# A change to a kernel

A Trainium2 kernel in raw Bass. Each change is traced through the code before it is run; then its result is given, and at the end why.

## The inputs

The reference program's inputs, by name, type and shape:

~~~text
L0_attn_x: float32 [8, 512, 128]
L0_attn_qkv_w: float32 [384, 128]
L0_attn_out_w: float32 [128, 128]
L0_attn_hex_w: float32 [6, 128]
L0_attn_hamming_lambda_logit: float32 []
L0_attn_q6_w: float32 [6, 128]
L0_attn_transforms: float32 [7, 6, 6]
L0_attn_transform_weights: float32 [16, 7]
L0_attn_scale_logit: float32 []
L0_attn_sips_alpha: float32 [1]
L0_attn_sips_beta: float32 [1]
L0_ffn_W_r: float32 [128, 128]
L0_ffn_W_k: float32 [128, 128]
L0_ffn_W_v: float32 [128, 128]
L0_ffn_mu_r: float32 [128]
L0_ffn_mu_k: float32 [128]
~~~

## The kernel

This version passes the check below. Parts that the changes do not touch are left out, as marked.

~~~python
from contextlib import ExitStack
import concourse.bass as bass
from concourse import mybir
from concourse.alu_op_type import AluOpType as ALU
ACT = mybir.ActivationFunctionType
AX = mybir.AxisListType
F32 = mybir.dt.float32
BF16 = mybir.dt.bfloat16
DVE0_ONES = 1
DVE0_BETA = 7
DVE0_WEIGHTS = 11
DVE0_TWMAX = 13
DVE0_TW = 19
DVE0_TWT = 20
DVE0_LATTICE = 21
DVE0_ABS = 22
DVE0_SHIFT = 31
DVE0_END = 38
P = 128
LEVELS = 3
LN_EPS = 1e-5
TEMP = 0.5
QUADS = 4
PAIRS_PER_QUAD = 5
PAIRS = QUADS * PAIRS_PER_QUAD
LAST_OF_GROUP = [1, 1, 3, 3, 4]
PAIR_BUFFERS = 10
PSUM_PAIRS = 3
BIAS_LAG = 1
EXP_LAG = 2
VALUES_LAG = 6
Q, K, J, G = range(4)
PREP_UNITS = {0: ["xT"], 2: ["q"], 3: ["k"], 4: ["F"], 7: ["G"], 9: ["v"]}
POST_UNITS = {1: ["oT0"], 6: ["oT1"], 8: ["aT"], 10: ["y"], 14: ["x1T"], 16: ["kk"], 17: ["rr"], 18: ["kv"]}
ACT_UNITS = {"xT", "q", "k", "F", "kk", "rr"}
def period_uses(post, prep):
    uses = []
    for t in range(PAIRS):
        uses += PREP_UNITS.get(t, []) if prep else []
        uses += POST_UNITS.get(t, []) if post else []
    return uses
class Side:
    def __init__(self, batches):
        self.last = batches - 1
        self.prologue = self.first = period_uses(False, True)
        self.steady = period_uses(True, True)
        self.end = self.epilogue = period_uses(True, False)
    def uses(self, b):
        if not isinstance(b, int):
            return self.steady
        return {-1: self.prologue, 0: self.first, self.last: self.end,
                self.last + 1: self.epilogue}.get(b, self.steady)
    @staticmethod
    def of(uses, act):
        return sum((u in ACT_UNITS) == act for u in uses)
    def start(self, b, act):
        if isinstance(b, int) and b < 1:
            return 0 if b < 0 else self.of(self.prologue, act)
        if isinstance(b, int) and b > self.last:
            return self.start(self.last, act) + self.of(self.end, act)
        return (b - 1) * self.of(self.steady, act) + self.of(self.prologue + self.first, act)
    def through(self, b, use):
        act = use in ACT_UNITS
        uses = self.uses(b)
        return self.start(b, act) + self.of(uses[:uses.index(use) + 1], act)
    def before(self, b, use):
        n = self.uses(b).index(use)
        if n:
            last = self.uses(b)[n - 1]
            return last in ACT_UNITS, self.through(b, last)
        if isinstance(b, int) and b < 0:
            return None
        last = (self.uses(b - 1) if isinstance(b, int) else self.steady)[-1]
        assert last not in ACT_UNITS
        return False, self.start(b, False)
def build(nc, x, qkv_w, out_w, hex_w, lam_logit, q6_w, transforms, transform_weights, scale_logit,
          alpha, beta, w_r, w_k, w_v, mu_r, mu_k, out):
    B, T, D = x.shape
    H, NT = transform_weights.shape
    NB = hex_w.shape[0]
    HD = D // H
    JB = T // P
    assert D == P and H == 4 * QUADS and JB == 4 and B % 2 == 0
    QK_ROWS = LEVELS * LEVELS * HD
    LAT_ROWS = LEVELS * LEVELS * NB
    SHIFT_ROW = 2 * LAT_ROWS
    BIAS_ROWS = SHIFT_ROW + LEVELS
    HEX_J, HEX_I = 32, 96
    NP = HD * 2
    side_units = Side(B)
    with ExitStack() as ctx:
        def sb(name, shape, dt=F32):
            return ctx.enter_context(nc.sbuf_tensor(name, shape, dt))
        def sem(name):
            return ctx.enter_context(nc.semaphore(name))
        raw = ctx.enter_context(nc.psum_tensor("raw", [P, PSUM_PAIRS, 1024], F32))
        side_bank = ctx.enter_context(nc.psum_tensor("side_bank", [P, 512], F32))
        sums = ctx.enter_context(nc.psum_tensor("sums", [P, 512], F32))
        ident = sb("ident", [P, P])
# ... lines 100 to 102 left out
        woT = sb("woT", [P, P])
        w_r_mix = [sb(f"w_r_mix{n}", [P, P]) for n in range(2)]
        w_k_mix = [sb(f"w_k_mix{n}", [P, P]) for n in range(2)]
        w_vT = sb("w_vT", [P, P])
# ... lines 107 to 124 left out
        minus_half = sb("minus_half", [P, JB])
# ... lines 126 to 142 left out
        x_res = sb("x_res", [P, JB, D])
        sums_sb = sb("sums_sb", [P, 2, T])
        den_inv = sb("den_inv", [P, 2, JB, H // 2])
        attnT = sb("attnT", [P, T])
        res = sb("res", [P, JB, D])
        bn = sb("bn", [P, JB, 6])
        mean_var = sb("mean_var", [P, JB, 2])
        var_eps = sb("var_eps", [P, JB])
        rstd = sb("rstd", [P, JB])
        x1 = sb("x1", [P, JB, D])
        attn = x1
        x1T = sb("x1T", [P, 1 + T])
        gated = sb("gated", [P, JB, D])
        k_act = sb("k_act", [P, T])
        r_tanh = sb("r_tanh", [P, JB, D])
        final = sb("final", [P, JB, D])
        scratch = nc.dram_tensor("scratch", [3, LEVELS, P, T], BF16, kind="Internal").ap()
        lattice_i = nc.dram_tensor("lattice_i", [LEVELS, NB * H, T], BF16, kind="Internal").ap()
        hamming_i = nc.dram_tensor("hamming_i", [LEVELS, NB, T], BF16, kind="Internal").ap()
        ones_dram = nc.dram_tensor("ones_dram", [H, LEVELS * T], BF16, kind="Internal").ap()
# ... lines 163 to 175 left out
        scores_done = sem("scores_done")
        exp_done = sem("exp_done")
        mask_done = sem("mask_done")
        pv_done = sem("pv_done")
        sums_read = sem("sums_read")
        dve_unit = sem("dve_unit")
        act_unit = sem("act_unit")
        dve_freed = sem("dve_freed")
        act_freed = sem("act_freed")
        x_in = sem("x_in")
        j_ready = sem("j_ready")
        hi_done, mid_done = sem("hi_done"), sem("mid_done")
        rest_done, lo_done = sem("rest_done"), sem("lo_done")
        SCR_DMAS = [1, 1, 1, 2]
        scr_in = [sem(f"scratch_in{n}") for n in range(4)]
        STACK_DMAS = [1, LEVELS, 2, 1 + LEVELS]
        stack_in = [sem(f"stack_in{n}") for n in range(4)]
        first_qk, first_g, second_in = sem("first_qk_in"), sem("first_g_in"), sem("second_in")
        xres_in = sem("xres_in")
        den_done, attn_done = sem("den_done"), sem("attn_done")
        res_done = sem("res_done")
        bn_done, aggr_done = sem("bn_done"), sem("aggr_done")
        eps_done, rstd_done = sem("eps_done"), sem("rstd_done")
        centred = sem("centred")
        norm_done = sem("norm_done")
        kact_done = sem("kact_done")
        gate_done = sem("gate_done")
        stored = sem("stored")
        passed = sem("passed")
        block = ctx.enter_context(nc.Block())
        def side_place(b, use):
            if isinstance(b, int) and b < 0 and use in ("q", "k"):
                u = "qk".index(use)
                return raw[:, 2, 512 * u:512 * (u + 1)]
            return side_bank[:]
        def pair_units(t):
            quad, p = divmod(t, PAIRS_PER_QUAD)
            if p < 2:
                return [[(4 * quad + r, 0, 0, T)] for r in (2 * p, 2 * p + 1)]
            if p < 4:
                return [[(4 * quad + r, 1, 0, 3 * P), (4 * quad + r, 3, 3 * P, P)] for r in (2 * p - 4, 2 * p - 3)]
            return [[(4 * quad + r, 2, (r % 2) * 2 * P, 2 * P) for r in (2 * u, 2 * u + 1)] for u in range(2)]
        def last_of_group(t):
            quad, p = divmod(t, PAIRS_PER_QUAD)
            return quad * PAIRS_PER_QUAD + LAST_OF_GROUP[p]
        def pair_probs(t):
            return probs[:, t % PAIR_BUFFERS]
        def lagged(b, t, lag):
            return (b, t - lag) if t >= lag else (b - 1, t - lag + PAIRS)
        def stand_alone(eng):
            eng.sem_inc(passed, 1)
        @block.sync
        def _(sp):
# ... lines 229 to 231 left out
            for at, w in ((0, q6_w), (HEX_J, hex_w)):
                sp.dma_start(w_nat[at:at + LEVELS * NB, 7, :],
                             w.unsqueeze(0).broadcast_to([LEVELS, NB, D])).then_inc(s_wf, 16)
            sp.dma_start(w_nat[HEX_I:HEX_I + NB, 7, :], hex_w).then_inc(s_wf, 16)
            sp.dma_start(scal[:, 3:4], beta.partition_broadcast(P)).then_inc(s_beta, 16)
# ... lines 237 to 250 left out
            def to_dram(kind):
                done = scr_in[kind]
                if kind == G:
                    sp.dma_start(lattice_i.rearrange("l p i -> p l i"), parts[0:NB * H, G]).then_inc(done, 16)
                    sp.dma_start(hamming_i.rearrange("l p i -> p l i"),
                                 parts[HEX_I:HEX_I + NB, G]).then_inc(done, 16)
                else:
                    sp.dma_start(scratch[kind].rearrange("l p i -> p l i"), parts[:, kind]).then_inc(done, 16)
            def load_stack(kind, par, ready, heads=(0, H)):
                first, n = heads[0] * T, (heads[1] - heads[0]) * T
                if kind == Q:
                    src = scratch[Q].rearrange("l (d h) i -> (l d) (h i)", h=H)[:, first:first + n]
                    sp.dma_start(q_stack[par][:, first:first + n],
                                 src.unsqueeze(0).broadcast_to([LEVELS, LEVELS * HD, n])).then_inc(ready, 16)
                for level in range(LEVELS):
                    r, ham = level * LEVELS * HD, LAT_ROWS + level * LEVELS * NB
                    if kind == K:
                        src = scratch[K, level].rearrange("(d h) i -> d (h i)", h=H)[:, first:first + n]
                        sp.dma_start(k_stack[par][r:r + LEVELS * HD, first:first + n],
                                     src.unsqueeze(0).broadcast_to([LEVELS, HD, n])).then_inc(ready, 16)
                    if kind == G:
                        src = hamming_i.rearrange("l e i -> (l e) i").unsqueeze(1)
                        sp.dma_start(i_stack[par][ham:ham + LEVELS * NB, first:first + n].rearrange(
                                         "e (h i) -> e h i", i=T),
                                     src.broadcast_to([LEVELS * NB, n // T, T])).then_inc(ready, 16)
                if kind == J:
                    for at, row in ((0, 0), (LAT_ROWS, HEX_J)):
                        sp.dma_start(j_stack[par][at:at + LAT_ROWS, :],
                                     scratch[J][:, row:row + LEVELS * NB, :]).then_inc(ready, 16)
                if kind == G:
                    src = lattice_i.rearrange("l (e h) i -> (l e) (h i)", h=H)[:, first:first + n]
                    sp.dma_start(i_stack[par][0:LAT_ROWS, first:first + n],
                                 src.unsqueeze(0).broadcast_to([LEVELS, LEVELS * NB, n])).then_inc(ready, 16)
            def stacks(n, par):
                for kind in (Q, K, J, G):
                    sp.wait_ge(lo_done, 4 * n + kind + 1)
                    stand_alone(sp)
                    sp.wait_ge(stack_in[kind], 16 * STACK_DMAS[kind] * n)
                    to_dram(kind)
                if not (isinstance(n, int) and n < 2):
                    sp.wait_ge(raw_ready, PAIRS * (n - 1))
                    stand_alone(sp)
                    sp.wait_ge(bias_ready, PAIRS * (n - 1))
                for kind in (Q, K, J, G):
                    sp.wait_ge(scr_in[kind], 16 * SCR_DMAS[kind] * (n + 1))
                    load_stack(kind, par, stack_in[kind])
# ... lines 297 to 306 left out
                sp.wait_ge(scr_in[J], 16)
                load_stack(J, 0, stack_in[J])
                sp.wait_ge(scr_in[G], 16 * SCR_DMAS[G])
                load_stack(G, 0, first_g, (0, 4))
                sp.wait_ge(s_consts, 1)
                for n in range(2):
                    sp.dma_start(j_stack[n][SHIFT_ROW:BIAS_ROWS, :], shift_row).then_inc(s_const_rows, 16)
                for kind in (Q, K, G):
                    load_stack(kind, 0, second_in, (4, 8))
                for kind in (Q, K, G):
                    load_stack(kind, 0, stack_in[kind], (8, H))
            def period(b, par, post, prep):
                if post:
                    sp.wait_ge(dve_freed, side_units.start(b, False))
                    stand_alone(sp)
                    sp.dma_start(x_res[:], x[b - 1].rearrange("(n p) c -> p n c", p=P)).then_inc(xres_in, 16)
                if prep:
                    stacks(b + 1, 1 - par)
                if post:
                    store(b - 1)
            def store(n):
                sp.wait_ge(norm_done, 2 * (n + 1))
                stand_alone(sp)
                sp.dma_start(out[n].rearrange("(n p) c -> p n c", p=P), final[:]).then_inc(stored, 16)
                sp.wait_ge(stored, 16 * (n + 1))
                stand_alone(sp)
            first_stacks()
            period(0, 0, False, True)
            with sp.Fori(1, B - 2, 2) as i:
                period(i, 1, True, True)
                period(i + 1, 0, True, True)
            period(B - 1, 1, True, False)
            sp.wait_ge(dve_freed, side_units.start(B - 1, False) + side_units.of(side_units.end, False))
            sp.dma_start(x_res[:], x[B - 1].rearrange("(n p) c -> p n c", p=P)).then_inc(xres_in, 16)
            store(B - 1)
        @block.tensor
        def _(pe):
            def mm(o, lhsT, rhs, start=True, stop=True, **kw):
                return nc.tensor.matmul(o, lhsT, rhs, start=start, stop=stop, **kw)
            def scores(b, par, t):
                first = isinstance(b, int) and b == 0
                if first and t == 0:
                    pe.wait_ge(first_qk, 16 * (1 + LEVELS))
                elif first and t == PAIRS_PER_QUAD:
                    pe.wait_ge(second_in, 16 * (1 + LEVELS + 1 + LEVELS))
                elif t == (2 * PAIRS_PER_QUAD if first else 0):
                    pe.wait_ge(stack_in[Q], 16 * STACK_DMAS[Q] * (b + 1))
                    pe.wait_ge(stack_in[K], 16 * STACK_DMAS[K] * (b + 1))
                if first and t < PSUM_PAIRS:
                    pe.wait_ge(s_dve0, DVE0_END if t else DVE0_WEIGHTS)
                else:
                    before = t - PSUM_PAIRS if t >= PSUM_PAIRS else \
                        max(o for o in range(PAIRS) if o % PSUM_PAIRS == t) - PAIRS
                    pe.wait_ge(scores_done, PAIRS * b + before + 1)
                for u, bank in enumerate(pair_units(t)):
                    for h, jb, at, n in bank:
# ... lines 363 to 366 left out
            def biases(b, par, t):
                first = isinstance(b, int) and b == 0
                if t == 0:
                    pe.wait_ge(stack_in[J], 16 * STACK_DMAS[J] * (b + 1))
                if first and t == 0:
                    pe.wait_ge(first_g, 16 * (1 + LEVELS))
                    pe.wait_ge(s_const_rows, 16 * 4)
                elif t == (2 * PAIRS_PER_QUAD if first else 0):
                    pe.wait_ge(stack_in[G], 16 * STACK_DMAS[G] * (b + 1))
                pe.wait_ge(tanh_done, PAIRS * b + t + 1)
                for u, bank in enumerate(pair_units(t)):
                    for h, jb, at, n in bank:
                        last = mm(raw[:, t % PSUM_PAIRS, 512 * u + at:512 * u + at + n],
                                  j_stack[par][:, jb * P:(jb + 1) * P],
                                  i_stack[par][:, h * T + jb * P:(h + 1) * T])
                last.then_inc(bias_ready, 1)
            def weighted(b, par, t):
                quad, p = divmod(t, PAIRS_PER_QUAD)
                k, s = divmod(quad, 2)
                pe.wait_ge(mask_done, PAIRS * b + last_of_group(t) + 1)
                if t == 0:
                    pe.wait_ge(mid_done, 4 * (b + 1))
                if t == PAIRS // 2 or (t == 0 and not (isinstance(b, int) and b == 0)):
                    pe.wait_ge(sums_read, 2 * b + k)
                first_pair = last_of_group(t) - (1 if p < 4 else 0)
                def head(r, a, z):
                    return pair_probs(first_pair + (r // 2 if p < 4 else 0))[:, r % 2 if p < 4 else r // 2, a:z]
                jb, first, cols_of = [
                    (0, 0, lambda r: head(r, 0, T // 2)), (0, T // 2, lambda r: head(r, T // 2, T)),
                    (1, P, lambda r: head(r, 0, 3 * P)), (3, 3 * P, lambda r: head(r, 3 * P, T)),
                    (2, 2 * P, lambda r: head(r, (r % 2) * 2 * P, (r % 2 + 1) * 2 * P))][p]
                for r in range(4):
                    rhs = cols_of(r)
                    last = mm(sums[32 * r:32 * r + 32, first:first + rhs.shape[-1]],
                              values[par][:, jb, 4 * quad + r, :], rhs, start=(s == 0 and p == 0),
                              stop=(s == 1 and p == PAIRS_PER_QUAD - 1), skip_group_check=True)
                last.then_inc(pv_done, 1)
            def four(o, lhsT, rhs):
                for n in range(JB):
                    last = mm(o[:, n * P:(n + 1) * P], lhsT[:, n * P:(n + 1) * P], rhs)
                return last
            def four_transposes(o, src):
                for n in range(JB):
                    last = nc.tensor.transpose(o[:, n * P:(n + 1) * P], src(n), ident[:])
                return last
            def side(b, use):
                nx, pv = b + 1, b - 1
                o = side_place(b, use)
                before = side_units.before(b, use)
                if use == "F" and isinstance(b, int) and b < 0:
                    pe.wait_ge(act_freed, side_units.through(b, "xT"))
                elif before:
                    pe.wait_ge(act_freed if before[0] else dve_freed, before[1])
                done = act_unit if use in ACT_UNITS else dve_unit
                if use == "xT":
                    pe.wait_ge(x_in, 16 * (nx + 1))
                    last = four_transposes(o, lambda n: x_nat[:, n, :])
                elif use in ("q", "k"):
                    pe.wait_ge(act_freed, side_units.through(b, "xT"))
                    last = mm(o, wqT[:] if use == "q" else wkT[:], xT[:])
                elif use == "F":
                    last = mm(o, w_fT[:], xT[:])
                elif use == "v":
                    last = four(o, xT, wvT[:])
                elif use == "G":
                    pe.wait_ge(act_freed, side_units.through(b, "F"))
                    last = mm(o, lat_map[:], feats[:])
                elif use in ("oT0", "oT1"):
                    k = int(use[-1])
                    pe.wait_ge(sums_read, 2 * pv + 1 + k)
                    last = four_transposes(o, lambda n: sums_sb[:, k, n * P:(n + 1) * P])
                elif use == "aT":
                    pe.wait_ge(dve_freed, side_units.through(b, "oT1"))
                    last = four_transposes(o, lambda n: attn[:, n, :])
                elif use == "y":
                    pe.wait_ge(dve_freed, side_units.through(b, "aT"))
                    last = four(o, attnT, woT[:])
                elif use == "x1T":
                    pe.wait_ge(norm_done, 2 * pv + 1)
                    last = four_transposes(o, lambda n: x1[:, n, :])
                elif use == "kk":
                    pe.wait_ge(dve_freed, side_units.through(b, "x1T"))
                    mm(o, w_k_mix[0][:], x1T[:, 1:1 + T], stop=False)
                    last = mm(o, w_k_mix[1][:], x1T[:, 0:T], start=False)
                elif use == "rr":
                    pe.wait_ge(dve_freed, side_units.through(b, "x1T"))
                    for n in range(JB):
                        mm(o[:, n * P:(n + 1) * P], x1T[:, 1 + n * P:1 + (n + 1) * P], w_r_mix[0][:], stop=False)
                        last = mm(o[:, n * P:(n + 1) * P], x1T[:, n * P:(n + 1) * P], w_r_mix[1][:], start=False)
                elif use == "kv":
                    pe.wait_ge(kact_done, pv + 1)
                    last = four(o, k_act, w_vT[:])
                last.then_inc(done, 1)
            def period(b, par, post, prep):
                for t in range(PAIRS):
                    def ahead():
                        if t + 1 < PAIRS:
                            scores(b, par, t + 1)
                        elif prep:
                            scores(b + 1, 1 - par, 0)
                    def lag(stage, lag):
                        if t >= lag or post:
                            batch, pair = lagged(b, t, lag)
                            stage(batch, par if t >= lag else 1 - par, pair)
                    lag(biases, BIAS_LAG)
                    for use in (PREP_UNITS.get(t, []) if prep else []) + (POST_UNITS.get(t, []) if post else []):
                        side(b, use)
                    lag(weighted, VALUES_LAG)
                    ahead()
            def transposed(out, names):
                for n, src in enumerate(names):
                    last = nc.tensor.transpose(out[:, n * P:(n + 1) * P], src, ident[:])
                return last
# ... lines 480 to 482 left out
            pe.wait_ge(s_wf, 16 * 3)
            transposed(raw[:, 0], [w_nat[:, n, :] for n in (0, 1, 7, 2)]).then_inc(s_wT, 1)
            pe.wait_ge(s_dve0, DVE0_WEIGHTS)
            for use in ("q", "k", "F"):
                side(-1, use)
            pe.wait_ge(s_dve0, DVE0_TW)
            nc.tensor.transpose(raw[0:NT, 1, 0:H], tw[:], ident[0:H, 0:H]).then_inc(s_twT, 1)
            pe.wait_ge(s_dve0, DVE0_TWT)
            for e in range(NB):
                last = mm(raw[0:NB, 1, 512 + e * H:512 + (e + 1) * H],
                          tr_sb[:].rearrange("t (d e) -> t d e", e=NB)[:, :, e], twT[:])
            last.then_inc(s_lat, 1)
            pe.wait_ge(s_dve0, DVE0_LATTICE)
            side(-1, "G")
            pe.wait_ge(s_dve0, DVE0_ABS)
            mm(raw[:, 1, 0:H], ones[0:NB, 0:P], lat_abs[:]).then_inc(s_bound, 1)
            side(-1, "v")
            scores(0, 0, 0)
            pe.wait_ge(s_w_late, 16 * 6)
            pe.wait_ge(s_zero, 2)
            transposed(raw[:, 2], [wo_perm] + [w_nat[:, n, :] for n in (4, 5, 6)]).then_inc(s_wT, 1)
            period(0, 0, False, True)
            with pe.Fori(1, B - 2, 2) as i:
                period(i, 1, True, True)
                period(i + 1, 0, True, True)
            period(B - 1, 1, True, False)
            for t in range(PAIRS - BIAS_LAG, PAIRS):
                biases(B - 1, 1, t)
            for t in range(PAIRS - VALUES_LAG, PAIRS):
                weighted(B - 1, 1, t)
            for t in sorted(POST_UNITS):
                for use in POST_UNITS[t]:
                    side(B, use)
        @block.scalar
        def _(act):
            def tanh(b, t):
                act.wait_ge(raw_ready, PAIRS * b + t + 1)
                if not (isinstance(b, int) and b == 0 and t < PAIR_BUFFERS):
                    act.wait_ge(pv_done, PAIRS * b + last_of_group(t) - PAIR_BUFFERS + 1)
                nc.scalar.activation(pair_probs(t), raw[:, t % PSUM_PAIRS, :].rearrange("p (u i) -> p u i", u=2),
                                     ACT.Tanh).then_inc(tanh_done, 1)
            def exp(b, t):
                act.wait_ge(scores_done, PAIRS * b + t + 1)
                nc.scalar.activation(pair_probs(t), pair_probs(t), ACT.Exp).then_inc(exp_done, 1)
            def side(b, use):
                nx, pv = b + 1, b - 1
                early = isinstance(b, int) and b < 0
                o = side_place(b, use)
                act.wait_ge(act_unit, side_units.through(b, use))
                if use == "xT":
                    ins = nc.scalar.activation(xT[:], o, ACT.Copy)
                elif use in ("q", "k"):
                    kind = Q if use == "q" else K
                    if early:
                        act.wait_ge(s_dve0, DVE0_BETA)
                    else:
                        act.wait_ge(lo_done, 4 * (nx - 1) + kind + 1)
                    ins = nc.scalar.activation(whole[:, kind, :], o, ACT.Copy,
                                               scale=cols[:, 2:3] if use == "q" else 1.0)
                elif use == "F":
                    if not early:
                        act.wait_ge(j_ready, nx)
                    ins = nc.scalar.activation(feats[:], o, ACT.Tanh)
                elif use == "kk":
                    ins = nc.scalar.activation(k_act[:], o, ACT.Relu)
                elif use == "rr":
                    ins = nc.scalar.activation(r_tanh[:].rearrange("p n c -> p (n c)"), o, ACT.Tanh, scale=0.5)
                ins.then_inc(act_freed, 1)
                if use == "kk":
                    act.wait_ge(act_freed, side_units.through(b, "kk"))
                    nc.scalar.activation(k_act[:], k_act[:], ACT.Square).then_inc(kact_done, 1)
            def sides(b, t, post, prep):
                for use in (PREP_UNITS.get(t, []) if prep else []) + (POST_UNITS.get(t, []) if post else []):
                    if use in ACT_UNITS:
                        side(b, use)
            def period(b, par, post, prep):
                if prep:
                    act.wait_ge(act_unit, side_units.start(b, True))
                    act.dma_start(x_nat[:], x[b + 1].rearrange("(n p) c -> p n c", p=P)).then_inc(x_in, 16)
                for t in range(PAIRS):
                    tanh(b, t)
                    if t >= EXP_LAG or post:
                        exp(*lagged(b, t, EXP_LAG))
                    sides(b, t, post, prep)
            side(-1, "xT")
            side(-1, "q")
            act.wait_ge(s_small, 16 * 5)
            nc.scalar.activation(tanhs[:], scal[:, 0:2], ACT.Tanh, scale=0.5).then_inc(s_tanhs, 1)
            act.wait_ge(s_dve0, DVE0_TWMAX)
            nc.scalar.activation(tw_exp[:], tw[:], ACT.Exp, bias=tw_max[:], scale=1.0 / TEMP,
                                 accum_out=tw_sum[:]).then_inc(s_twexp, 1)
            side(-1, "k")
            side(-1, "F")
            act.wait_ge(s_dve0, DVE0_SHIFT)
            nc.scalar.activation(shift_row, shift_col[0:1].broadcast_to([1, LEVELS, T]),
                                 ACT.Copy).then_inc(s_consts, 1)
            period(0, 0, False, True)
            with act.Fori(1, B - 2, 2) as i:
                period(i, 1, True, True)
                period(i + 1, 0, True, True)
            period(B - 1, 1, True, False)
            for t in range(PAIRS - EXP_LAG, PAIRS):
                exp(B - 1, t)
            for t in sorted(POST_UNITS):
                for use in POST_UNITS[t]:
                    if use in ACT_UNITS:
                        side(B, use)
        @block.gpsimd
        def _(pool):
            nc.gpsimd.memset(ident[:], 0.0).then_inc(s_pool0, 1)
            pool.wait_ge(s_pool0, 1)
            nc.gpsimd.affine_select(out=ident[:], in_=ident[:], compare_op=ALU.not_equal, fill=1.0, base=0,
                                    pattern=[[-1, P]], channel_multiplier=1).then_inc(s_ident, 1)
            for n in range(2):
                nc.gpsimd.memset(values[n][:], 0.0).then_inc(s_pool0, 1)
            pool.wait_ge(s_pool0, 3)
            for n in range(2):
                for s in range(2):
                    v = values[n][:].rearrange("p j (k s r) m -> p (j k) s r m", k=2, s=2)
                    nc.gpsimd.memset(v[:, :, s, :, NP * s + HD], 1.0).then_inc(s_pool0, 1)
            def mask(b, t):
                v, p = pair_probs(t), t % PAIRS_PER_QUAD
                if p < 4:
                    blocks = [v[:, :, 0:P]] + ([v[:, :, 3 * P:T]] if p >= 2 else [])
                else:
                    blocks = [v.rearrange("p u (r i) -> p (u r) i", r=2)[:, :, 0:P]]
                pool.wait_ge(exp_done, PAIRS * b + t + 1)
                stand_alone(pool)
                for v in blocks:
                    last = nc.gpsimd.affine_select(out=v, in_=v, compare_op=ALU.is_ge, fill=0.0, base=0,
                                                   pattern=[[0, v.shape[1]], [1, P]], channel_multiplier=-1)
                last.then_inc(mask_done, 1)
            def rest(n, kind):
                pool.wait_ge(hi_done, 4 * n + kind + 1)
                w = whole[:, kind, :]
                nc.gpsimd.tensor_tensor(w, w, parts[:, kind, 0, :], ALU.subtract).then_inc(rest_done, 1)
            def lo(n, kind):
                pool.wait_ge(mid_done, 4 * n + kind + 1)
                nc.gpsimd.tensor_tensor(parts[:, kind, 2, :], whole[:, kind, :], parts[:, kind, 1, :],
                                        ALU.subtract).then_inc(lo_done, 1)
            def inv_std(n, which):
                m = 2 * n + which
                pool.wait_ge(aggr_done, JB * (m + 1))
                stand_alone(pool)
                nc.gpsimd.tensor_scalar(var_eps[:], mean_var[:, :, 1], LN_EPS, None, ALU.add).then_inc(eps_done, 1)
                pool.wait_ge(eps_done, m + 1)
                nc.gpsimd.tensor_tensor(rstd[:], var_eps[:], minus_half[:], ALU.pow).then_inc(rstd_done, 1)
            def norm(n, which):
                dst, m = x1 if which == 0 else final, 2 * n + which
                nc.gpsimd.tensor_tensor(dst[:], res[:], mean_var[:, :, 0:1].broadcast_to([P, JB, D]),
                                        ALU.subtract).then_inc(centred, 1)
                pool.wait_ge(rstd_done, m + 1)
                pool.wait_ge(centred, m + 1)
                nc.gpsimd.tensor_tensor(dst[:], dst[:], rstd[:].unsqueeze(2).broadcast_to([P, JB, D]),
                                        ALU.mult).then_inc(norm_done, 1)
            PREP = {4: [(rest, Q)], 5: [(rest, K)], 6: [(rest, J)], 7: [(lo, Q)], 8: [(lo, K), (rest, G)], 9: [(lo, J)], 10: [(lo, G)]}
            POST = {11: [(inv_std, 0)], 12: [(norm, 0)], 19: [(inv_std, 1), (norm, 1)]}
            def period(b, par, post, prep):
                for t in range(PAIRS):
                    if t >= EXP_LAG or post:
                        mask(*lagged(b, t, EXP_LAG))
                    for stage, *a in PREP.get(t, []) if prep else []:
                        stage(b + 1, *a)
                    for stage, *a in POST.get(t, []) if post else []:
                        stage(b - 1, *a)
            for kind in (K, J):
                rest(0, kind)
                lo(0, kind)
            period(0, 0, False, True)
            with pool.Fori(1, B - 2, 2) as i:
                period(i, 1, True, True)
                period(i + 1, 0, True, True)
            period(B - 1, 1, True, False)
            for t in range(PAIRS - EXP_LAG, PAIRS):
                mask(B - 1, t)
            for t in sorted(POST):
                for stage, *a in POST[t]:
                    stage(B - 1, *a)
        @block.vector
        def _(dve):
            made = [0]
            def link(ins):
                made[0] += 1
                ins.then_inc(s_dve0, 1)
                dve.wait_ge(s_dve0, made[0])
            def mark(value):
                assert made[0] == value, (made[0], value)
            v = nc.vector
            def main(b, t):
                dve.wait_ge(bias_ready, PAIRS * b + t + 1)
                dve.wait_ge(tanh_done, PAIRS * b + t + 1)
                o = pair_probs(t)
                v.scalar_tensor_tensor(out=o, in0=o, scalar=scal[:, 2:3],
                                       in1=raw[:, t % PSUM_PAIRS, :].rearrange("p (u i) -> p u i", u=2),
                                       op0=ALU.mult, op1=ALU.add).then_inc(scores_done, 1)
            def unit(b, use):
                dve.wait_ge(dve_unit, side_units.through(b, use))
                return side_bank[:]
            def hi(n, kind):
                if kind in (Q, K):
                    dve.wait_ge(act_freed, side_units.through(n - 1, "qk"[kind]))
                elif kind == G:
                    dve.wait_ge(dve_freed, side_units.through(n - 1, "G"))
                else:
                    dve.wait_ge(j_ready, n + 1)
                if not (isinstance(n, int) and n == 0):
                    dve.wait_ge(scr_in[kind], 16 * SCR_DMAS[kind] * n)
                v.tensor_copy(parts[:, kind, 0, :], whole[:, kind, :]).then_inc(hi_done, 1)
            def mid(n, kind):
                dve.wait_ge(rest_done, 4 * n + kind + 1)
                v.tensor_copy(parts[:, kind, 1, :], whole[:, kind, :]).then_inc(mid_done, 1)
            def values_in(n):
                o = unit(n - 1, "v")
                if isinstance(n, int) and n < 2:
                    dve.wait_ge(s_pool0, 3 + 4)
                else:
                    dve.wait_ge(pv_done, PAIRS * (n - 1))
                for s in range(2):
                    dst = values[parity[0]][:].rearrange("p j (k s r) m -> p (j k) s r m", k=2, s=2)
                    src = o.rearrange("p (j s r d) -> p j s r d", s=2, r=4, d=HD)
                    last = v.tensor_copy(dst[:, :, s, :, NP * s:NP * s + HD], src[:, :, s])
                last.then_inc(dve_freed, 1)
            def features_j(n):
                dve.wait_ge(act_freed, side_units.through(n - 1, "F"))
                if not (isinstance(n, int) and n == 0):
                    dve.wait_ge(lo_done, 4 * n)
                v.tensor_scalar(whole[:, J, :], feats[:], j_scale[:], None, ALU.mult).then_inc(j_ready, 1)
            def features_i(n):
                v.tensor_copy(whole[:, G, :], unit(n - 1, "G")).then_inc(dve_freed, 1)
            def sums_out(n, k):
                dve.wait_ge(pv_done, PAIRS * n + (k + 1) * PAIRS // 2)
                v.tensor_copy(sums_sb[:, k, :], sums[:]).then_inc(sums_read, 1)
            def normalise(n, k):
                o = unit(n + 1, f"oT{k}").rearrange("p (n q m) -> p n q m", n=JB, m=NP)
                v.reciprocal(den_inv[:, k], o[:, :, :, HD]).then_inc(den_done, 1)
                dve.wait_ge(den_done, 2 * n + k + 1)
                dst = attn[:].rearrange("p n (k q d) -> p n k q d", k=2, d=HD)[:, :, k]
                v.tensor_tensor(dst, o[:, :, :, 0:HD],
                                den_inv[:, k].unsqueeze(3).broadcast_to([P, JB, H // 2, HD]),
                                ALU.mult).then_inc(dve_freed, 1)
            def attn_out(n):
                v.tensor_copy(attnT[:], unit(n + 1, "aT")).then_inc(dve_freed, 1)
            def stats(n, which):
                if which == 0:
                    dve.wait_ge(dve_freed, side_units.through(n + 1, "y"))
                else:
                    dve.wait_ge(gate_done, n + 1)
                for blk in range(JB):
                    v.bn_stats(bn[:, blk, :], res[:, blk, :]).then_inc(bn_done, 1)
                dve.wait_ge(bn_done, JB * (2 * n + which + 1))
                stand_alone(dve)
                for blk in range(JB):
                    v.bn_aggr(mean_var[:, blk, :], bn[:, blk, :]).then_inc(aggr_done, 1)
            def residual(n):
                o = unit(n + 1, "y").rearrange("p (n c) -> p n c", n=JB)
                dve.wait_ge(xres_in, 16 * (n + 1))
                v.tensor_tensor(res[:], o, x_res[:], ALU.add).then_inc(dve_freed, 1)
            def x1_out(n):
                v.tensor_copy(x1T[:, 1:1 + T], unit(n + 1, "x1T")).then_inc(dve_freed, 1)
            def gate(n):
                o = unit(n + 1, "kv").rearrange("p (n c) -> p n c", n=JB)
                dve.wait_ge(act_freed, side_units.through(n + 1, "rr"))
                v.scalar_tensor_tensor(out=gated[:], in0=r_tanh[:], scalar=1.0, in1=o, op0=ALU.add,
                                       op1=ALU.mult).then_inc(dve_freed, 1)
                dve.wait_ge(dve_freed, side_units.through(n + 1, "kv"))
                v.scalar_tensor_tensor(out=res[:], in0=gated[:], scalar=0.5, in1=x1[:], op0=ALU.mult,
                                       op1=ALU.add).then_inc(gate_done, 1)
            PREP = {2: [(hi, Q)], 3: [(hi, K)], 4: [(features_j,)], 5: [(hi, J)], 6: [(mid, Q)], 7: [(features_i,), (hi, G), (mid, K)], 8: [(mid, J)], 9: [(values_in,), (mid, G)]}
            POST = {1: [(normalise, 0)], 6: [(normalise, 1)], 8: [(attn_out,)], 10: [(residual,), (stats, 0)], 14: [(x1_out,)], 18: [(gate,)], 19: [(stats, 1)]}
            def period(b, par, post, prep):
                parity[0] = 1 - par
                for t in range(PAIRS):
                    if t == 5 and post:
                        sums_out(b - 1, 1)
                    if t == 5 + PAIRS // 2:
                        sums_out(b, 0)
                    if t >= BIAS_LAG or post:
                        main(*lagged(b, t, BIAS_LAG))
                    for stage, *a in PREP.get(t, []) if prep else []:
                        stage(b + 1, *a)
                    for stage, *a in POST.get(t, []) if post else []:
                        stage(b - 1, *a)
            def rest_here(kind):
                dve.wait_ge(hi_done, kind + 1)
                dve.wait_ge(rest_done, kind) if kind else None
                w = whole[:, kind, :]
                v.tensor_tensor(w, w, parts[:, kind, 0, :], ALU.subtract).then_inc(rest_done, 1)
            def lo_here(kind):
                dve.wait_ge(mid_done, kind + 1)
                dve.wait_ge(lo_done, kind) if kind else None
                v.tensor_tensor(parts[:, kind, 2, :], whole[:, kind, :], parts[:, kind, 1, :],
                                ALU.subtract).then_inc(lo_done, 1)
# ... lines 775 to 851 left out
                    last = v.tensor_copy(dst, src)
            last.then_inc(s_zero, 1)
            link(v.tensor_scalar(mu_prev[:], mu[:], -1.0, 1.0, ALU.mult, ALU.add))
            dve.wait_ge(s_wT, 2)
            link(v.tensor_copy(woT[:], raw[:, 2, 0:P]))
            for n, w in enumerate((w_r_mix, w_k_mix)):
                src = raw[:, 2, (n + 1) * P:(n + 2) * P]
                link(v.tensor_scalar(w[0][:], src, mu[:, n:n + 1], None, ALU.mult))
                link(v.tensor_scalar(w[1][:], src, mu_prev[:, n:n + 1], None, ALU.mult))
            link(v.tensor_copy(w_vT[:], raw[:, 2, 3 * P:4 * P]))
            mark(DVE0_END)
            period(0, 0, False, True)
            with dve.Fori(1, B - 2, 2) as i:
                period(i, 1, True, True)
                period(i + 1, 0, True, True)
            period(B - 1, 1, True, False)
            for t in range(PAIRS - BIAS_LAG, PAIRS):
                main(B - 1, t)
            sums_out(B - 1, 1)
            for t in sorted(POST):
                for stage, *a in POST[t]:
                    stage(B - 1, *a)
INPUTS = ["L0_attn_x", "L0_attn_qkv_w", "L0_attn_out_w", "L0_attn_hex_w", "L0_attn_hamming_lambda_logit",
          "L0_attn_q6_w", "L0_attn_transforms", "L0_attn_transform_weights", "L0_attn_scale_logit",
          "L0_attn_sips_alpha", "L0_attn_sips_beta", "L0_ffn_W_r", "L0_ffn_W_k", "L0_ffn_W_v", "L0_ffn_mu_r",
          "L0_ffn_mu_k"]
def kernel(**inputs):
    import numpy as np
    import concourse.bacc as bacc
    from concourse import mybir as types
    from concourse.bass_utils import run_bass_kernel_spmd
    nc = bacc.Bacc("TRN2", target_bir_lowering=False, num_devices=1,
                   dynamic_dma_scratch_size=8192)
    arrays, args = {}, []
    for name in INPUTS:
        a = np.ascontiguousarray(inputs[name])
        a = a.reshape(a.shape or (1,))
        arrays[f"in_{name}"] = a
        args.append(nc.dram_tensor(f"in_{name}", a.shape, types.dt.from_np(a.dtype), kind="ExternalInput").ap())
    shape = inputs["L0_attn_x"].shape
    out = nc.dram_tensor("out", shape, types.dt.float32, kind="ExternalOutput").ap()
# ... lines 893 to 895 left out
~~~

## The check

Each version is built for the chip and then run in the instruction-level simulator with its race detector on. The run must end, and the outputs must be finite and agree with the reference within bounds. A version can fail by a data race, a semaphore race, a deadlock, NaN or inf, wrong values, a read of memory that it has not written, or a refusal by the build. The simulator fills memory that was never written with NaN and refuses most reads of bytes that still belong to an earlier tile.

## Change 1, to the kernel above

~~~diff
--- before.py
+++ after.py
@@ -201,6 +201,14 @@
         kact_done = sem("kact_done")
         gate_done = sem("gate_done")
         stored = sem("stored")
+        TAIL = ("first_sums_T", "den", "attn_first", "sums", "sums_T", "attn", "attn_T", "attn_T_out", "y", "res",
+                "bn", "aggr", "rstd", "x1", "x1_T", "x1_T_out", "kk", "rr", "relu", "kact", "sig", "kv", "gated",
+                "res2", "bn2", "aggr2", "rstd2", "final")
+        tail = {name: sem(f"tail_{name}") for name in TAIL}
+        HALVES = [(range(2 * n, 2 * n + 2), slice(2 * n, 2 * n + 2), slice(2 * n * P, (2 * n + 2) * P)) for n in range(2)]
+        def tail_bank(stage, half):
+            s = {"sums_T": 0, "attn_T": 1, "y": 2, "x1_T": 0, "kk": 1, "rr": 2, "kv": 0}[stage]
+            return raw[:, s, 512 * half:512 * (half + 1)]
         passed = sem("passed")
         block = ctx.enter_context(nc.Block())
         def side_place(b, use):
@@ -322,6 +330,9 @@
                     sp.dma_start(x_res[:], x[b - 1].rearrange("(n p) c -> p n c", p=P)).then_inc(xres_in, 16)
                 if prep:
                     stacks(b + 1, 1 - par)
+                if post and not prep:
+                    sp.wait_ge(dve_freed, side_units.through(b, "y"))
+                    sp.dma_start(x_res[:], x[b].rearrange("(n p) c -> p n c", p=P)).then_inc(xres_in, 16)
                 if post:
                     store(b - 1)
             def store(n):
@@ -336,9 +347,10 @@
                 period(i, 1, True, True)
                 period(i + 1, 0, True, True)
             period(B - 1, 1, True, False)
-            sp.wait_ge(dve_freed, side_units.start(B - 1, False) + side_units.of(side_units.end, False))
-            sp.dma_start(x_res[:], x[B - 1].rearrange("(n p) c -> p n c", p=P)).then_inc(xres_in, 16)
-            store(B - 1)
+            for half, (_, bs, _) in enumerate(HALVES):
+                sp.wait_ge(tail["final"], half + 1)
+                sp.dma_start(out[B - 1].rearrange("(n p) c -> p n c", p=P)[:, bs], final[:, bs]).then_inc(stored, 16)
+            sp.wait_ge(stored, 16 * (B + 1))
         @block.tensor
         def _(pe):
             def mm(o, lhsT, rhs, start=True, stop=True, **kw):
@@ -508,11 +520,49 @@
             period(B - 1, 1, True, False)
             for t in range(PAIRS - BIAS_LAG, PAIRS):
                 biases(B - 1, 1, t)
+            def transposes(o, src, blocks):
+                for n in blocks:
+                    last = nc.tensor.transpose(o[:, n * P:(n + 1) * P], src(n), ident[:])
+                return last
+            pe.wait_ge(sums_read, 2 * B - 1)
+            pe.wait_ge(dve_freed, side_units.start(B, False))
+            transposes(side_bank, lambda n: sums_sb[:, 0, n * P:(n + 1) * P],
+                       range(JB)).then_inc(tail["first_sums_T"], 1)
             for t in range(PAIRS - VALUES_LAG, PAIRS):
                 weighted(B - 1, 1, t)
-            for t in sorted(POST_UNITS):
-                for use in POST_UNITS[t]:
-                    side(B, use)
+            pe.wait_ge(scores_done, PAIRS * B)
+            for half, (blocks, _, _) in enumerate(HALVES):
+                pe.wait_ge(tail["sums"], half + 1)
+                transposes(tail_bank("sums_T", half), lambda n: sums_sb[:, 1, n * P:(n + 1) * P],
+                           blocks).then_inc(tail["sums_T"], 1)
+            for half, (blocks, _, _) in enumerate(HALVES):
+                pe.wait_ge(tail["attn_first"], 1)
+                pe.wait_ge(tail["attn"], half + 1)
+                transposes(tail_bank("attn_T", half), lambda n: attn[:, n, :], blocks).then_inc(tail["attn_T"], 1)
+            for half, (blocks, _, _) in enumerate(HALVES):
+                pe.wait_ge(tail["attn_T_out"], half + 1)
+                for n in blocks:
+                    last = mm(tail_bank("y", half)[:, n * P:(n + 1) * P], attnT[:, n * P:(n + 1) * P], woT[:])
+                last.then_inc(tail["y"], 1)
+            for half, (blocks, _, _) in enumerate(HALVES):
+                pe.wait_ge(tail["x1"], half + 1)
+                transposes(tail_bank("x1_T", half), lambda n: x1[:, n, :], blocks).then_inc(tail["x1_T"], 1)
+            for half, (blocks, _, cs) in enumerate(HALVES):
+                pe.wait_ge(tail["x1_T_out"], half + 1)
+                now, prev = slice(cs.start + 1, cs.stop + 1), cs
+                o = tail_bank("kk", half)[:, cs]
+                mm(o, w_k_mix[0][:], x1T[:, now], stop=False)
+                mm(o, w_k_mix[1][:], x1T[:, prev], start=False).then_inc(tail["kk"], 1)
+                for n in blocks:
+                    o = tail_bank("rr", half)[:, n * P:(n + 1) * P]
+                    mm(o, x1T[:, 1 + n * P:1 + (n + 1) * P], w_r_mix[0][:], stop=False)
+                    last = mm(o, x1T[:, n * P:(n + 1) * P], w_r_mix[1][:], start=False)
+                last.then_inc(tail["rr"], 1)
+            for half, (blocks, _, _) in enumerate(HALVES):
+                pe.wait_ge(tail["kact"], half + 1)
+                for n in blocks:
+                    last = mm(tail_bank("kv", half)[:, n * P:(n + 1) * P], k_act[:, n * P:(n + 1) * P], w_vT[:])
+                last.then_inc(tail["kv"], 1)
         @block.scalar
         def _(act):
             def tanh(b, t):
@@ -583,10 +633,22 @@
             period(B - 1, 1, True, False)
             for t in range(PAIRS - EXP_LAG, PAIRS):
                 exp(B - 1, t)
-            for t in sorted(POST_UNITS):
-                for use in POST_UNITS[t]:
-                    if use in ACT_UNITS:
-                        side(B, use)
+            for half, (_, _, cs) in enumerate(HALVES):
+                act.wait_ge(tail["attn_T"], half + 1)
+                nc.scalar.activation(attnT[:, cs], tail_bank("attn_T", half)[:, cs], ACT.Copy).then_inc(tail["attn_T_out"], 1)
+            for half, (_, _, cs) in enumerate(HALVES):
+                act.wait_ge(tail["x1_T"], half + 1)
+                nc.scalar.activation(x1T[:, cs.start + 1:cs.stop + 1], tail_bank("x1_T", half)[:, cs],
+                                     ACT.Copy).then_inc(tail["x1_T_out"], 1)
+            for half, (_, bs, cs) in enumerate(HALVES):
+                act.wait_ge(tail["kk"], half + 1)
+                nc.scalar.activation(k_act[:, cs], tail_bank("kk", half)[:, cs],
+                                     ACT.Relu).then_inc(tail["relu"], 1)
+                act.wait_ge(tail["relu"], half + 1)
+                nc.scalar.activation(k_act[:, cs], k_act[:, cs], ACT.Square).then_inc(tail["kact"], 1)
+                act.wait_ge(tail["rr"], half + 1)
+                nc.scalar.activation(r_tanh[:, bs, :], tail_bank("rr", half)[:, cs].rearrange("p (n c) -> p n c", c=D), ACT.Tanh,
+                                     scale=0.5).then_inc(tail["sig"], 1)
         @block.gpsimd
         def _(pool):
             nc.gpsimd.memset(ident[:], 0.0).then_inc(s_pool0, 1)
@@ -643,7 +705,7 @@
                         mask(*lagged(b, t, EXP_LAG))
                     for stage, *a in PREP.get(t, []) if prep else []:
                         stage(b + 1, *a)
-                    for stage, *a in POST.get(t, []) if post else []:
+                    for stage, *a in POST.get(t, []) if post and (prep or t < PAIRS - 1) else []:
                         stage(b - 1, *a)
             for kind in (K, J):
                 rest(0, kind)
@@ -655,9 +717,16 @@
             period(B - 1, 1, True, False)
             for t in range(PAIRS - EXP_LAG, PAIRS):
                 mask(B - 1, t)
-            for t in sorted(POST):
-                for stage, *a in POST[t]:
-                    stage(B - 1, *a)
+            inv_std(B - 2, 1)
+            norm(B - 2, 1)
+            for after, done, m in (("aggr", "rstd", 2 * B - 2), ("aggr2", "rstd2", 2 * B)):
+                for half, (_, bs, _) in enumerate(HALVES):
+                    pool.wait_ge(tail[after], 2 * (half + 1))
+                    nc.gpsimd.tensor_scalar(var_eps[:, bs], mean_var[:, bs, 1], LN_EPS, None,
+                                            ALU.add).then_inc(eps_done, 1)
+                    pool.wait_ge(eps_done, m + half + 1)
+                    nc.gpsimd.tensor_tensor(rstd[:, bs], var_eps[:, bs], minus_half[:, bs],
+                                            ALU.pow).then_inc(tail[done], 1)
         @block.vector
         def _(dve):
             made = [0]
@@ -867,10 +936,58 @@
             period(B - 1, 1, True, False)
             for t in range(PAIRS - BIAS_LAG, PAIRS):
                 main(B - 1, t)
-            sums_out(B - 1, 1)
-            for t in sorted(POST):
-                for stage, *a in POST[t]:
-                    stage(B - 1, *a)
+            def split_heads(o):
+                return o.rearrange("p (n q m) -> p n q m", n=JB, m=NP)
+            def divide(k, bs, o, made, done):
+                v.reciprocal(den_inv[:, k, bs], o[:, bs, :, HD]).then_inc(tail["den"], 1)
+                dve.wait_ge(tail["den"], made)
+                dst = attn[:].rearrange("p n (k q d) -> p n k q d", k=2, d=HD)[:, bs, k]
+                v.tensor_tensor(dst, o[:, bs, :, 0:HD],
+                                den_inv[:, k, bs].unsqueeze(3).broadcast_to([P, bs.stop - bs.start, H // 2, HD]),
+                                ALU.mult).then_inc(tail[done], 1)
+            def tail_stats(half, blocks, res_name, bn_name, aggr_name):
+                dve.wait_ge(tail[res_name], half + 1)
+                for n in blocks:
+                    v.bn_stats(bn[:, n, :], res[:, n, :]).then_inc(tail[bn_name], 1)
+                dve.wait_ge(tail[bn_name], 2 * (half + 1))
+                for n in blocks:
+                    v.bn_aggr(mean_var[:, n, :], bn[:, n, :]).then_inc(tail[aggr_name], 1)
+            def tail_norm(half, blocks, rstd_name, dst, done):
+                dve.wait_ge(tail[rstd_name], half + 1)
+                for n in blocks:
+                    last = v.tensor_scalar(dst[:, n, :], res[:, n, :], mean_var[:, n, 0:1], rstd[:, n:n + 1],
+                                           ALU.subtract, ALU.mult)
+                last.then_inc(tail[done], 1)
+            dve.wait_ge(tail["first_sums_T"], 1)
+            divide(0, slice(0, JB), split_heads(side_bank[:]), 1, "attn_first")
+            dve.wait_ge(pv_done, PAIRS * B)
+            for half, (_, _, cs) in enumerate(HALVES):
+                v.tensor_copy(sums_sb[:, 1, cs], sums[:, cs]).then_inc(tail["sums"], 1)
+            for half, (_, bs, _) in enumerate(HALVES):
+                dve.wait_ge(tail["sums_T"], half + 1)
+                divide(1, bs, split_heads(tail_bank("sums_T", half)), half + 2, "attn")
+            dve.wait_ge(xres_in, 16 * B)
+            dve.wait_ge(norm_done, 2 * (B - 1))
+            for half, (blocks, bs, cs) in enumerate(HALVES):
+                dve.wait_ge(tail["y"], half + 1)
+                y = tail_bank("y", half).rearrange("p (n c) -> p n c", c=D)
+                v.tensor_tensor(res[:, bs], y[:, bs], x_res[:, bs], ALU.add).then_inc(tail["res"], 1)
+                tail_stats(half, blocks, "res", "bn", "aggr")
+            for half, (blocks, _, _) in enumerate(HALVES):
+                tail_norm(half, blocks, "rstd", x1, "x1")
+            for half, (blocks, bs, cs) in enumerate(HALVES):
+                dve.wait_ge(tail["sig"], half + 1)
+                dve.wait_ge(tail["kv"], half + 1)
+                kv = tail_bank("kv", half).rearrange("p (n c) -> p n c", c=D)
+                v.scalar_tensor_tensor(out=gated[:, bs], in0=r_tanh[:, bs], scalar=1.0, in1=kv[:, bs], op0=ALU.add,
+                                       op1=ALU.mult).then_inc(tail["gated"], 1)
+                dve.wait_ge(tail["gated"], half + 1)
+                v.scalar_tensor_tensor(out=res[:, bs], in0=gated[:, bs], scalar=0.5, in1=x1[:, bs], op0=ALU.mult,
+                                       op1=ALU.add).then_inc(tail["res2"], 1)
+                tail_stats(half, blocks, "res2", "bn2", "aggr2")
+            dve.wait_ge(stored, 16 * (B - 1))
+            for half, (blocks, _, _) in enumerate(HALVES):
+                tail_norm(half, blocks, "rstd2", final, "final")
 INPUTS = ["L0_attn_x", "L0_attn_qkv_w", "L0_attn_out_w", "L0_attn_hex_w", "L0_attn_hamming_lambda_logit",
           "L0_attn_q6_w", "L0_attn_transforms", "L0_attn_transform_weights", "L0_attn_scale_logit",
           "L0_attn_sips_alpha", "L0_attn_sips_beta", "L0_ffn_W_r", "L0_ffn_W_k", "L0_ffn_W_v", "L0_ffn_mu_r",
~~~

### Trace

**1. Hunks in order.**
- Declarations: 28 semaphores `tail[...]`; `HALVES` gives blocks 0-1 or 2-3, columns 0:256 or 256:512; `tail_bank` gives `raw[:, s, 512*half:...]`, bank 2s+half.
- Sync `period`: in the last period, loads `x[B-1]` into `x_res` after `through(b, "y")`.
- Sync end: two half stores of `final`, then `stored >= 16*(B+1)`.
- Tensor end: transposes into `side_bank`, then halved stages in `raw`.
- Scalar end: `attnT`, `x1T`, `k_act`, `r_tanh` by halves.
- Pool `period`: skips `POST[19]` in the last period; pool end runs it later, then `var_eps`, `rstd` by halves.
- Vector end: `attn`, `sums_sb`, `res`, `bn`, `mean_var`, `x1`, `gated`, `final` by halves.

**2. Shapes.** T=512, H=16, HD=8, NP=16. A bank is 512 fp32; `split_heads` gives n=4, q=8, m=16. Half 1 writes columns 256:512 of the odd bank and the readers take `[:, bs]` or `[:, cs]` there. PSUM is read only by ScalarE and VectorE, one PSUM tensor input each. `tail_norm` uses two fp32 pointer scalars, the same dtype. The 28 new semaphores join about 65 against 256 in hardware; what the allocator reserves is not printed.

**3. Sync.** The second `x_res` load waits `dve_freed >= through(B-1,"y")`, the increment of `residual(B-2)`, the last reader of the old contents. That residual waited `xres_in >= 16*(B-1)`, so one load is in flight at a time; the count becomes 16B, which the vector tail waits for. `store(B-2)` waits `norm_done >= 2(B-1)`, reached by the deferred `norm(B-2, 1)`, and brings `stored` to 16(B-1). The two halves give 16(B+1). The vector wait `stored >= 16*(B-1)` precedes both half stores through `tail["final"]`, so only `store(B-2)` meets it.

**4. Pool deferral.** `inv_std(B-2, 1)` has m=2B-3, waits `aggr_done >= 4(2B-2)`, given by `stats(B-2, 1)` at vector t=19, which needs no deferred work. `eps_done` is then 2B-2. Tail round one, m=2B-2: waits 2B-1, 2B. Round two, m=2B: 2B+1, 2B+2. Counts match. `var_eps` and `rstd` are rewritten after `tail["aggr"]`, which follows `dve.wait_ge(norm_done, 2*(B-1))`; the same wait guards `res` and `mean_var`. Round two follows `aggr2`, downstream of `tail["x1"]`, the readers of round one's `rstd`.

**5. `side_bank` and `sums_sb[:,0]`.** `sums_out(B-1, 0)` is increment 2(B-1)+1 = 2B-1, matching the wait. `start(B, False)` = `start(B-1)` plus the six vector uses of `end`, the last being "kv", the first instruction of `gate(B-2)` and last reader of `side_bank`. The bank is free.

**6. Is `attn` free when `divide(0, ...)` writes it?** `attn = x1`. The last reader of `x1` for batch B-2 on VectorE is the second instruction of `gate`: `in1=x1[:]`, `.then_inc(gate_done, 1)`. `stats(B-2, 1)` waits `gate_done >= B-1` on VectorE at t=19, before the tail. The TensorE reader "x1T" finished before `x1_out`. The deferred `norm(B-2, 1)` writes `final`, not `x1`. Closed by the `gate_done` wait. `den_inv` readers `normalise(B-2, k)` are covered through `dve_freed` and `first_sums_T`. `tail["den"]` counts 1, 2, 3 against `made` = 1, `half + 2`.

**7. `sums` and `sums_sb[:,1]`.** `pv_done >= PAIRS*B` ends all writes to `sums`. The old reader of `sums_sb[:,1]`, "oT1", was consumed by `normalise(B-2, 1)`. In `weighted(B-1, 1, 14..19)` no new waits arise; `mask_done` comes from pool, whose masks now precede the deferred norm.

**8. Deadlock around the early transposes.** TensorE waits on `dve_freed` for "kv" before `weighted(14..19)`. `gate(B-2)` at vector t=18 needs "kv" and "rr", issued in the tensor period. VectorE then runs `main(18)`, stats, `main(19)`, needing `biases(19)`, issued before. `tanh(B-1, 19)` waits `pv_done >= 20b + 19 - 10 + 1`, pair 9, done in the period. No cycle.

**9. `raw` banks.** `scores_done >= PAIRS*B` ends the `main` reads; `tanh` precedes each `main`.
- Slot 0: `sums_T` read by `divide(1)`; rewritten by `x1_T` after `tail["attn"]` both halves; read by ScalarE. `kv` half 0 writes bank 0 after `x1_T_out >= 2`, waited in the `kk` loop.
- Slot 1: `attn_T` read by ScalarE, `attn_T_out >= 2` waited before `kk`.
- Slot 2: `y` read by the residual adds; `rr` half 0 follows `tail["x1"] >= 2`, downstream of `res`, `aggr`, `rstd` of both halves.
- Concurrent reads: ScalarE on banks 2-5 while VectorE reads banks 0-1; halves sit in different banks.

The `kk` group is start then accumulate, back to back; each `rr` block closes before the next `start`. No group loses its written-bits.

**10. `x1` rewritten by `tail_norm`.** The readers are the `attn_T` transposes of blocks 0-1, 2-3. Chain: `attn_T` → `attn_T_out` → `y` → `res` → `aggr` → `rstd`, per half. Ordered. `divide(0)` and `divide(1)` write disjoint columns k; TensorE waits both `attn_first` and `attn`. `last.then_inc` on the second block carries both writes of a half.

**11. `x1T`.** Half 0 writes columns 1:257; `kk` half 0 reads 1:257 and 0:256, `rr` reads at most column 256. ScalarE half 1 writes 257:513: disjoint. Half 1 reads 256:513 after `x1_T_out >= 2`. Column 0 is written by no printed line; its setup is in omitted lines and the diff leaves it alone. The old readers, "kk" and "rr" of B-2, completed before TensorE's later increments, since the Trainium skill, "TensorE: Matmul & The Clock Gate", states matmuls end in program order.

**12. ScalarE buffers.** `attnT` (old reader "y"), `k_act` (old reader "kv") and `r_tanh` (old reader `gate`, covered by `dve_freed` at TensorE) are all upstream of the waited tensor increments. Relu to Square has the `relu` wait. `kact` is followed by `kv`.

**13. Second round on VectorE.** `res[:, bs]` rewrite: readers `tail_norm` and `bn_stats` are upstream of `sig` and `kv`. `x1[:, bs]` read: written upstream of the same. `bn` rewrite follows `aggr` likewise. `mean_var` half 0 rewrite: pool readers and `tail_norm` are upstream. The final `tail_norm` reads `mean_var` after `rstd2`, downstream of `aggr2`. `bn` in round one: old readers `bn_aggr(B-2)` precede `norm_done`. `final` is guarded by `stored`.

**14. Semaphore ambiguity.** Each tail semaphore has one incrementing engine, in order. `bn`, `aggr` wait 2 and 4, with half 1's increments issued after half 0's. The two closing stores share `stored`, waited only at the full total. Several new instructions follow two waits without `stand_alone`; the Trainium skill does not say how the builder folds consecutive waits, so nothing is concluded from it.

**15. Weighing.** No printed line shows an unordered access, a wrong count or a cycle. The riskiest new access is `divide(0, ...)` writing `attn`, alias of `x1`, early, closed by `dve.wait_ge(gate_done, n + 1)` in `stats`; next is `res` against the deferred norm, closed by `dve.wait_ge(norm_done, 2 * (B - 1))`. Residual risk lies in the semaphore count and in same-engine ordering as the detector sees it. The forecast is a pass.

Verdict before the run: it passes the check (chance of passing: 70 in 100).

### Result

The version passed the check.

## Why change 1 passed

A near version failed with a data race:

~~~text
PsumBankConflict: PSUM bank conflict (core 0): DVE READ(raw) and the earlier PE WRITE(raw) both use PSUM bank 5, partitions 0-31, and nothing orders them: the earlier instruction is PE instruction #2022 and engine DVE is only synchronized with PE instructions through #2020.
Prior Instruction I-1925 :  PE Matmult out=[dt.float32@raw_set+2944:[[3072, 128], [1, 128]]] in=[dt.float32@ident_set:[[128, 128], [1, 128]], dt.float32@sums_sb_set+896:[[1024, 128], [1, 128]]] start_tensor_calc=True stop_tensor_calc=True is_transpose=True tile_size=(128, 128) tile_position=(0, 0)  update:S[tail_sums_T]++1
[cut]
~~~

From that version to this one (the hunks that bear on the fault; 5 others are left out):

~~~diff
--- before.py
+++ after.py
@@ -207,4 +207,7 @@
         tail = {name: sem(f"tail_{name}") for name in TAIL}
         HALVES = [(range(2 * n, 2 * n + 2), slice(2 * n, 2 * n + 2), slice(2 * n * P, (2 * n + 2) * P)) for n in range(2)]
+        def tail_bank(stage, half):
+            s = {"sums_T": 0, "attn_T": 1, "y": 2, "x1_T": 0, "kk": 1, "rr": 2, "kv": 0}[stage]
+            return raw[:, s, 512 * half:512 * (half + 1)]
         passed = sem("passed")
         block = ctx.enter_context(nc.Block())
@@ -531,26 +534,26 @@
             for half, (blocks, _, _) in enumerate(HALVES):
                 pe.wait_ge(tail["sums"], half + 1)
-                transposes(raw[:, 2, 512:1024], lambda n: sums_sb[:, 1, n * P:(n + 1) * P],
+                transposes(tail_bank("sums_T", half), lambda n: sums_sb[:, 1, n * P:(n + 1) * P],
                            blocks).then_inc(tail["sums_T"], 1)
             for half, (blocks, _, _) in enumerate(HALVES):
                 pe.wait_ge(tail["attn_first"], 1)
                 pe.wait_ge(tail["attn"], half + 1)
-                transposes(raw[:, 0, 0:512], lambda n: attn[:, n, :], blocks).then_inc(tail["attn_T"], 1)
+                transposes(tail_bank("attn_T", half), lambda n: attn[:, n, :], blocks).then_inc(tail["attn_T"], 1)
             for half, (blocks, _, _) in enumerate(HALVES):
                 pe.wait_ge(tail["attn_T_out"], half + 1)
                 for n in blocks:
-                    last = mm(raw[:, 0, 512 + n * P:512 + (n + 1) * P], attnT[:, n * P:(n + 1) * P], woT[:])
+                    last = mm(tail_bank("y", half)[:, n * P:(n + 1) * P], attnT[:, n * P:(n + 1) * P], woT[:])
                 last.then_inc(tail["y"], 1)
             for half, (blocks, _, _) in enumerate(HALVES):
                 pe.wait_ge(tail["x1"], half + 1)
-                transposes(raw[:, 1, 0:512], lambda n: x1[:, n, :], blocks).then_inc(tail["x1_T"], 1)
+                transposes(tail_bank("x1_T", half), lambda n: x1[:, n, :], blocks).then_inc(tail["x1_T"], 1)
             for half, (blocks, _, cs) in enumerate(HALVES):
                 pe.wait_ge(tail["x1_T_out"], half + 1)
                 now, prev = slice(cs.start + 1, cs.stop + 1), cs
-                o = raw[:, 1, 512 + cs.start:512 + cs.stop]
+                o = tail_bank("kk", half)[:, cs]
                 mm(o, w_k_mix[0][:], x1T[:, now], stop=False)
                 mm(o, w_k_mix[1][:], x1T[:, prev], start=False).then_inc(tail["kk"], 1)
                 for n in blocks:
-                    o = side_bank[:, n * P:(n + 1) * P]
+                    o = tail_bank("rr", half)[:, n * P:(n + 1) * P]
                     mm(o, x1T[:, 1 + n * P:1 + (n + 1) * P], w_r_mix[0][:], stop=False)
                     last = mm(o, x1T[:, n * P:(n + 1) * P], w_r_mix[1][:], start=False)
@@ -963,10 +966,10 @@
             for half, (_, bs, _) in enumerate(HALVES):
                 dve.wait_ge(tail["sums_T"], half + 1)
-                divide(1, bs, split_heads(raw[:, 2, 512:1024]), half + 2, "attn")
+                divide(1, bs, split_heads(tail_bank("sums_T", half)), half + 2, "attn")
             dve.wait_ge(xres_in, 16 * B)
             dve.wait_ge(norm_done, 2 * (B - 1))
             for half, (blocks, bs, cs) in enumerate(HALVES):
                 dve.wait_ge(tail["y"], half + 1)
-                y = raw[:, 0, 512:1024].rearrange("p (n c) -> p n c", c=D)
+                y = tail_bank("y", half).rearrange("p (n c) -> p n c", c=D)
                 v.tensor_tensor(res[:, bs], y[:, bs], x_res[:, bs], ALU.add).then_inc(tail["res"], 1)
                 tail_stats(half, blocks, "res", "bn", "aggr")
~~~

The weak point is the split of each tail stage into halves: TensorE writes half 1 while VectorE or ScalarE reads half 0, and no wait orders the two. The deciding rule is stated by the Trainium skill, "PSUM — Partial Sum Buffer": two engines on one bank and quadrant collide even on disjoint columns, so PSUM is guarded by bank. The line `return raw[:, s, 512 * half:512 * (half + 1)]` gives each half its own bank, 2s + half.

The near version put both halves of `sums_T` in `raw[:, 2, 512:1024]`, columns 2560 to 3071 of a 3072-column row, bank 5. The message's `raw_set+2944` is 2560 + 3·128 and `sums_sb_set+896` is 512 + 3·128: block 3, the last transpose of half 1, which carries `update:S[tail_sums_T]++1`. The message is cut before it names the reader; the one VectorE read of bank 5 that fits its numbers is `divide(1, ...)` of half 0, which had waited only `dve.wait_ge(tail["sums_T"], half + 1)` with value 1; #2020 is two instructions before #2022, the end of half 0.

With `tail_bank`, that read is in bank 0 and the half 1 transposes go to bank 1. Message and skill page agree. By the page the near version would risk `PSUM_COLLISION` and wrong reads on a chip; neither version was run there.

The trace in hindsight. The forecast was right. Step 9 decided it with "halves sit in different banks", resting on step 1's bank 2s+half, though it gave this one clause and step 15 ranked `attn` and `res` as riskier. Step 9 holds one false clause: "ScalarE on banks 2-5 while VectorE reads banks 0-1". ScalarE also reads banks 0 and 1 through `tail_bank("x1_T", half)`; those reads are ordered after `divide(1, ...)` and before `kv`. The clause also omits that VectorE reads banks 4 and 5 through `tail_bank("y", half)`; those reads end before `rr` is written there, since TensorE has waited `tail["x1"]` for both halves, and so before ScalarE reads those banks. The semaphore counts of steps 3 to 8 recount correctly. Step 11 rested on left-out lines for column 0 of `x1T`. The pass settles, for the build and simulator, the semaphore total (step 2), that column, and the consecutive waits (step 14).

To carry over. When a matmul or transpose stage is split into halves so that a reader starts on the first half early, compute the PSUM bank of each half and check that the second half's TensorE writes land in another bank than the first half's read. Disjoint columns of one bank are not enough.
